# A change to a kernel

A Trainium2 kernel in raw Bass. Each change is traced through the code before it is run; then its result is given, and at the end why.

## The inputs

From the reference program:

~~~python
kernel_name = 'mk_flamingo_gated_d1_seqx_r4_7e94e8'
~~~

The reference program's inputs, by name, type and shape:

~~~text
x: float32 [4, 512, 512]
ctx_1024: float32 [4, 512, 256]
g_xattn: float32 [1]
g_ffn: float32 [1]
L0_xattn_Wq: float32 [128, 256]
L0_xattn_bq: float32 [128]
L0_xattn_Wk: float32 [128, 256]
L0_xattn_bk: float32 [128]
L0_ffn_gate_w: float32 [1408, 512]
L0_ffn_up_w: float32 [1408, 512]
L0_ffn_down_w: float32 [512, 1408]
L0_ffn_gate_s: float32 [1408]
L0_ffn_up_s: float32 [1408]
L0_ffn_down_s: float32 [512]
~~~

## The kernel

This version passes the check below. Parts that the changes do not touch are left out, as marked.

~~~python
import concourse.bass as bass
from concourse import mybir
from concourse.alu_op_type import AluOpType as ALU
from contextlib import ExitStack
P = 128
B, S, C, D, F = 4, 512, 256, 128, 1408
T = S // P
CT = C // P
NU = F // P
UW = 2 * T * P + S
EPS = 1e-5
HI, LO = 0, 1
Q, K = 0, 1
GATE, UP = 0, 1
WARM_UP = 8
DMA = 16
RAW = 2
CTX = 3
AHEAD = 3
EVENTS = [("unit", 1), ("unit", 2), ("unit", 3), ("unit", 4), ("unit", 5), ("turn", (0, 1)),
          ("unit", 6), ("turn", (2,)), ("unit", 7), ("turn", (3,)), ("unit", 8), ("unit", 9), ("unit", 10),
          ("unit", NU)]
LAST_EVENTS = [e for e in EVENTS if e[0] == "unit" and e[1] < NU]
NE = len(EVENTS)
NTURN = sum(e[0] == "turn" for e in EVENTS)
STATS_AFTER, NORM_AFTER, SHIFT_AFTER = 2, 4, 7
FLAG_BATCH, FLAG_TURN = 1, (2,)
def flamingo_kernel(nc, x, xT, ctxT, wqk, consts, wu, down_s, out):
    f32, f32r, i32 = mybir.dt.float32, mybir.dt.float32r, mybir.dt.int32
    ACT = mybir.ActivationFunctionType
    AX = mybir.AxisListType
    ds = bass.ds
    with ExitStack() as stack:
        def sb(name, shape, dt=f32):
            return stack.enter_context(nc.sbuf_tensor(name, shape, dt))
        def sem(name):
            return stack.enter_context(nc.semaphore(name))
        X = sb("X", [P, B * T, S])
        Whi = sb("Whi", [P, NU, UW], f32r)
        wraw = sb("wraw", [P, RAW, UW])
        actT = sb("actT", [P, 2, 2, T, S], f32r)
        mixT = sb("mixT", [P, 2, T, S], f32r)
        work = sb("work", [P, T, S])
        xraw = sb("xraw", [P, T, S])
        xn = sb("xn", [P, T, S])
        craw = sb("craw", [P, CTX, CT, S])
        dsb = sb("dsb", [P, S])
        ident = sb("ident", [P, P])
        ones = sb("ones", [P, 1])
        half = sb("half", [P, T])
# ... lines 51 to 65 left out
        rinv = sb("rinv", [P, T])
# ... lines 67 to 70 left out
        csp = [late[:, q * 2048:(q + 1) * 2048].rearrange("p (a c s) -> p a c s", a=2, c=CT) for q in range(2)]
# ... lines 72 to 78 left out
        scaled = xraw
        wlo = actT[:, 1, LO, :, :].rearrange("p k s -> p (k s)")
        def fl(ap):
            return ap.bitcast(f32)
        sc = stack.enter_context(nc.psum_tensor("sc", [P, T, S], f32))
        slot = stack.enter_context(nc.psum_tensor("slot", [P, T, S], f32))
        wqk_in, small_in, xt_in, dsb_in = (sem(n) for n in ("wqk_in", "small_in", "xt_in", "dsb_in"))
        ctx_in = [sem(f"ctx_in{b}") for b in range(B)]
        ctx0_half_in, ctx0_half_hi, ctx0_half_lo = (sem(n) for n in ("ctx0_half_in", "ctx0_half_hi", "ctx0_half_lo"))
# ... lines 88 to 91 left out
        wqk_hi, wqk_lo, ctx_hi = sem("wqk_hi"), sem("wqk_lo"), sem("ctx_hi")
        ctx_lo = [sem(f"ctx_lo{b}") for b in range(B)]
        proj_done, qk_hi, qk_lo = sem("proj_done"), sem("qk_hi"), sem("qk_lo")
        score_done, max_ready, exp_done, inv_ready, attn_ready = (sem(n) for n in (
            "score_done", "max_ready", "exp_done", "inv_ready", "attn_ready"))
        turned, turned_hi, turned_lo = sem("turned"), sem("turned_hi"), sem("turned_lo")
        xt_hi, xt_lo = sem("xt_hi"), sem("xt_lo")
        stats_raw, stats_ready, var_ready, rstd_ready, s1_ready, scale_ready = (sem(n) for n in (
            "stats_raw", "stats_ready", "var_ready", "rstd_ready", "s1_ready", "scale_ready"))
        mix_done, shifted, x1_added = sem("mix_done"), sem("shifted"), sem("x1_added")
        w_hi, w_checked, odd_summed, odd_total, flag_ready, dsb_ready = (sem(n) for n in (
            "w_hi", "w_checked", "odd_summed", "odd_total", "flag_ready", "dsb_ready"))
        stats2_raw, stats2_ready, var2_ready, rstd2_ready, shift2_ready, normed = (sem(n) for n in (
            "stats2_raw", "stats2_ready", "var2_ready", "rstd2_ready", "shift2_ready", "normed"))
        turned2, first_hi, first_lo = sem("turned2"), sem("first_hi"), sem("first_lo")
        slot_ready, slot_free, silu_done, hid_hi, hid_lo, next_hi = (sem(n) for n in (
            "slot_ready", "slot_free", "silu_done", "hid_hi", "hid_lo", "next_hi"))
        bank_done, out_free, y_ready, y_last, y_out = (sem(n) for n in (
            "bank_done", "out_free", "y_ready", "y_last", "y_out"))
        g_raw, g_wlo, g_stats, g_agg, g_var, g_rstd, g_norm, g_turned, g_thi, g_tlo = (sem(n) for n in (
            "g_raw", "g_wlo", "g_stats", "g_agg", "g_var", "g_rstd", "g_norm", "g_turned", "g_thi", "g_tlo"))
        g_gu, g_silu, g_hid, g_hhi, g_hlo, g_down, g_scaled, g_added, g_out = (sem(n) for n in (
            "g_gu", "g_silu", "g_hid", "g_hhi", "g_hlo", "g_down", "g_scaled", "g_added", "g_out"))
        block = stack.enter_context(nc.Block())
        def by_weights(eng, general, fast):
            eng.wait_ge(flag_ready, 1)
            some = eng.value_load(flag[0:1, 0:1], min_val=0, max_val=1)
            with eng.If(some > 0):
                general()
            with eng.Else():
                fast()
        def events(b):
            for j, (kind, what) in enumerate(LAST_EVENTS if b == B - 1 else EVENTS):
                yield kind, what, b * NE + 1 + j, (1 + j) % 2
        def proj_out(b, m):
            return sc[:, m, :] if b == B - 1 else slot[:, (2, 0, 2)[b] + m, :]
        def gate_up_weight(i, m, k):
            return Whi[:, i, (m * T + k) * P:(m * T + k + 1) * P]
        def down_weight(i):
            return Whi[:, i, 2 * T * P:UW]
        @block.sync
        def _(sp):
            def load_weights(u):
                if u >= RAW:
                    sp.wait_ge(w_checked, u - RAW + 1)
                sp.dma_start(wraw[:, u % RAW, :], wu[u]).then_inc(w_in[u % RAW], DMA)
            def load_xt(b):
                if b > 0:
                    sp.wait_ge(xt_lo, b * T)
                sp.dma_start(xraw[:, :, :].rearrange("p k l -> p (k l)"), xT[b]).then_inc(xt_in, DMA)
            def load_x(b):
                sp.dma_start(X[:, b * T:(b + 1) * T, :].rearrange("p t n -> p (t n)"), x[b]).then_inc(x_in[b], DMA)
            def load_context(b):
                if b == CTX:
                    sp.wait_ge(ctx_lo[0], 1)
                sp.dma_start(craw[:, b % CTX, :, :].rearrange("p c s -> p (c s)"), ctxT[b]).then_inc(ctx_in[b], DMA)
            sp.dma_start(wqraw, wqk).then_inc(wqk_in, DMA)
            sp.dma_start(small[:, :], consts).then_inc(small_in, DMA)
            load_context(1)
            load_context(2)
            load_xt(0)
            load_x(0)
            load_context(3)
            load_x(1)
            sp.dma_start(dsb[:, :], down_s.partition_broadcast(P)).then_inc(dsb_in, DMA)
            load_xt(1)
            load_weights(0)
            load_weights(1)
            load_x(2)
            load_x(3)
            load_xt(2)
            load_xt(3)
            for u in range(2, NU):
                load_weights(u)
            for b in range(B - 1):
                sp.wait_ge(y_ready, (b + 1) * T)
                sp.dma_start(out[b], scaled[:, :, :].rearrange("p t n -> p (t n)")).then_inc(y_out, DMA)
            def last_out():
                b = B - 1
                for t, done, count in ((0, y_ready, b * T + 1), (1, y_last, 1), (2, y_ready, b * T + 2), (3, y_last, 2)):
                    sp.wait_ge(done, count)
                    sp.dma_start(out[b][:, t * S:(t + 1) * S], scaled[:, t, :]).then_inc(y_out, DMA)
            def general():
                last_out()
                sp.wait_ge(y_out, (B - 1 + T) * DMA)
                with sp.Fori(0, B) as b:
                    for i in range(NU):
                        if i == 0:
                            sp.wait_ge(g_norm, b + 1)
                        else:
                            sp.wait_ge(g_wlo, b * NU + i)
                        sp.dma_start(wraw[:, 0, :], wu[i]).then_inc(g_raw, DMA)
                    sp.wait_ge(g_added, b + 1)
                    sp.dma_start(out[ds(b, 1)].rearrange("o p f -> (o p) f"),
                                 scaled[:, :, :].rearrange("p t n -> p (t n)")).then_inc(g_out, DMA)
                sp.wait_ge(g_out, B * DMA)
            def fast():
                last_out()
                sp.wait_ge(y_out, (B - 1 + T) * DMA)
            by_weights(sp, general, fast)
        @block.tensor
        def _(pe):
            MM = nc.tensor.matmul
            def project(b):
                w, ctx = wqs, csp[b % 2]
                if b == 0:
                    pe.wait_ge(ctx0_half_hi, 1)
                else:
                    pe.wait_ge(ctx_hi, b + 1)
                if b == 2:
                    pe.wait_ge(qk_lo, 2)
                if b == B - 1:
                    pe.wait_ge(exp_done, T + 2)
                for m in (Q, K):
                    steps = [(HI, HI, 0), (LO, HI, 0), (HI, HI, 1), (LO, HI, 1), (HI, LO, 0), (HI, LO, 1)]
                    for n, (wp, cp, c) in enumerate(steps):
                        if b == 0 and m == Q and (wp, n) == (LO, 1):
                            pe.wait_ge(wqk_lo, 1)
                        if b == 0 and m == Q and n == 2:
                            pe.wait_ge(ctx_hi, 1)
                        if b == 0 and m == Q and n == 4:
                            pe.wait_ge(ctx0_half_lo, 1)
                        if m == Q and n == (5 if b == 0 else 4):
                            pe.wait_ge(ctx_lo[b], 1)
                        last = MM(proj_out(b, m), w[:, wp, m, c, :], ctx[:, cp, c, :],
                                  start=(n == 0), stop=(n == len(steps) - 1))
                    last.then_inc(proj_done, 1)
            def scores(b):
                qk = qks[b % 2]
# ... lines 221 to 224 left out
                for t in range(T):
# ... lines 226 to 229 left out
                    MM(sc[:, t, :], qk[:, LO, Q, q], qk[:, HI, K, :], start=False, stop=False)
                    MM(sc[:, t, :], qk[:, HI, Q, q], qk[:, LO, K, :], start=False, stop=True).then_inc(score_done, 1)
            def turn(bank, src, k):
                for t in range(T):
                    last = nc.tensor.transpose(bank[:, t * P:(t + 1) * P], src[:, t, k * P:(k + 1) * P], ident[:, :])
                return last
            def turn_attention(b, h):
                pe.wait_ge(attn_ready, (b + 1) * T)
                if b == 0:
                    pe.wait_ge(qk_lo, 4 + 2 * h)
                else:
                    pe.wait_ge(x1_added, (b - 1) * T + 2 * h + 2)
                turn(slot[:, 2 * h, :], work, 2 * h)
                turn(slot[:, 2 * h + 1, :], work, 2 * h + 1).then_inc(turned, 1)
            def mix(b, t):
                if t == 0:
                    pe.wait_ge(turned_lo, 2 * b + 1)
                pe.wait_ge(xt_lo, b * T + t + 1)
                steps = [s for h in range(2) for s in
                         [(k, xp, HI) for k in (2 * h, 2 * h + 1) for xp in (HI, LO)] +
                         [(k, HI, LO) for k in (2 * h, 2 * h + 1)]]
                for n, (k, xp, ap) in enumerate(steps):
                    if t == 0 and n == 6:
                        pe.wait_ge(turned_hi, 2 * b + 2)
                    if t == 0 and n == 10:
                        pe.wait_ge(turned_lo, 2 * b + 2)
                    last = MM(slot[:, t, :], actT[:, 0, xp, k, t * P:(t + 1) * P], mixT[:, ap, k, :],
                              start=(n == 0), stop=(n == len(steps) - 1))
                last.then_inc(mix_done, 1)
            def gate_up(b, i, s):
                pe.wait_ge(w_hi, i % NU + 1)
                buf = (b + 1 + i // NU) % 2
                for m in (GATE, UP):
                    for k in range(T):
                        for ap in (HI, LO):
                            last = MM(sc[:, 2 * s + m, :], gate_up_weight(i % NU, m, k), actT[:, buf, ap, k, :],
                                      start=(k == 0 and ap == HI), stop=(k == T - 1 and ap == LO))
                last.then_inc(slot_ready, 1)
            def down_step(i, t, hp):
                return MM(slot[:, t, :], mixT[:, hp, i % T, t * P:(t + 1) * P], down_weight(i),
                          start=(i == 0 and hp == HI), stop=(i == NU - 1 and hp == LO))
            def down(b, i):
                pe.wait_ge(hid_lo, b * NU + i + 1)
                for t in range(T):
                    if i == 0 and b == 0:
                        pe.wait_ge(x1_added, (B - 1) * T + t + 1)
                    if i == 0 and b > 0:
                        pe.wait_ge(out_free, (b - 1) * T + t + 1)
                    for hp in (HI, LO):
                        last = down_step(i, t, hp)
                    if i == NU - 1:
                        last.then_inc(bank_done, 1)
            def downs_after(b, i):
                if b < B - 1 or i < NU - 3:
                    return [i - 1]
                return {NU - 3: [], NU - 2: [], NU - 1: [NU - 4, NU - 3]}[i]
            def last_downs(b):
                pe.wait_ge(hid_lo, (b + 1) * NU)
                for t in range(T):
                    for i in (NU - 2, NU - 1):
                        for hp in (HI, LO):
                            last = down_step(i, t, hp)
                    last.then_inc(bank_done, 1)
            pe.wait_ge(ident_ready, 2)
            for n in range(WARM_UP):
                MM(sc[:, 0, 0:P], ident[:, :], ident[:, :], start=True, stop=True)
            pe.wait_ge(wqk_hi, 1)
            project(0)
# ... lines 298 to 300 left out
            for b in range(B):
                turn_attention(b, 0)
                if b < B - 1:
                    scores(b + 1)
                else:
                    pe.wait_ge(first_hi, 2)
                    pe.wait_ge(first_lo, 2)
                    gate_up(0, 0, 0)
                turn_attention(b, 1)
                mix(b, 0)
                mix(b, 1)
                if b == 0:
                    project(3)
                mix(b, 2)
                if b == 2:
                    pe.wait_ge(exp_done, B * T)
                    pe.wait_ge(normed, T)
                    for k in range(T):
                        last = turn(sc[:, k, :], xn, k)
                        if k % 2:
                            last.then_inc(turned2, 1)
                mix(b, 3)
            for b in range(B):
                for kind, what, e, s in events(b):
                    if e >= 2:
                        pe.wait_ge(slot_free, e - 1)
                    if kind == "unit":
                        if what == NU:
# ... lines 329 to 332 left out
                    else:
                        for n, k in enumerate(what):
                            if k == 0:
                                pe.wait_ge(normed, (b + 2) * T)
                            last = turn(sc[:, 2 * s + n, :], xn, k)
                        last.then_inc(slot_ready, 1)
                        if b == FLAG_BATCH and what == FLAG_TURN:
                            pe.wait_ge(odd_summed, 1)
                            MM(sc[0:1, 2 * s + 1, 0:1], oddp[:, 0:1], ones[:, 0:1], start=True, stop=True).then_inc(odd_total, 1)
            last_downs(B - 1)
            def general():
                with pe.Fori(0, B) as b:
                    pe.wait_ge(g_norm, b + 1)
                    for k in range(T):
                        last = turn(sc[:, k, :], xn, k)
                    last.then_inc(g_turned, 1)
                    pe.wait_ge(g_tlo, b + 1)
                    for i in range(NU):
                        pe.wait_ge(g_wlo, b * NU + i + 1)
                        for m in (GATE, UP):
                            for k in range(T):
                                low = wlo_part(m, k)
                                MM(sc[:, m, :], gate_up_weight(i, m, k), actT[:, 0, HI, k, :], start=(k == 0), stop=False)
                                MM(sc[:, m, :], gate_up_weight(i, m, k), actT[:, 0, LO, k, :], start=False, stop=False)
                                last = MM(sc[:, m, :], low, actT[:, 0, HI, k, :], start=False, stop=(k == T - 1))
                        last.then_inc(g_gu, 1)
                        pe.wait_ge(g_hlo, b * NU + i + 1)
                        for t in range(T):
                            h = slice(t * P, (t + 1) * P)
                            MM(slot[:, t, :], mixT[:, HI, 0, h], down_weight(i), start=(i == 0), stop=False)
                            MM(slot[:, t, :], mixT[:, LO, 0, h], down_weight(i), start=False, stop=False)
                            last = MM(slot[:, t, :], mixT[:, HI, 0, h], wlo[:, 2 * T * P:UW], start=False, stop=(i == NU - 1))
                        last.then_inc(g_down, 1)
            def wlo_part(m, k):
                return wlo[:, (m * T + k) * P:(m * T + k + 1) * P]
            def fast():
                pe.nop()
            by_weights(pe, general, fast)
        @block.scalar
        def _(act):
            A = nc.scalar.activation
            def context_hi(b):
                act.wait_ge(ctx_in[b], DMA)
                if b > 1:
                    act.wait_ge(proj_done, 2 * (b - 1))
                A(csp[b % 2][:, HI, :, :], craw[:, b % CTX, :, :], ACT.Copy).then_inc(ctx_hi, 1)
            def project_hi(b, m):
                act.wait_ge(proj_done, 2 * b + m + 1)
                if b > 1:
                    act.wait_ge(score_done, (b - 1) * T)
                A(qks[b % 2][:, HI, m, :], proj_out(b, m), ACT.Identity, bias=bias[:, m:m + 1]).then_inc(qk_hi, 1)
            def exp(b, t):
                act.wait_ge(max_ready, b * T + t + 1)
                A(work[:, t, :], sc[:, t, :], ACT.Exp, bias=nmax[:, t:t + 1],
                  accum_out=rsum[:, t:t + 1]).then_inc(exp_done, 1)
            def divide(b, t):
                act.wait_ge(inv_ready, b * T + t + 1)
                A(work[:, t, :], work[:, t, :], ACT.Copy, scale=rinv[:, t:t + 1]).then_inc(attn_ready, 1)
            def turned_hi_half(b, h):
                k = 2 * h
                act.wait_ge(turned, 2 * b + h + 1)
                A(mixT[:, HI, k:k + 2, :], slot[:, k:k + 2, :], ACT.Copy).then_inc(turned_hi, 1)
            def x_hi(b, t):
                if t == 0:
                    act.wait_ge(xt_in, (b + 1) * DMA)
                if b > 0:
                    act.wait_ge(mix_done, (b - 1) * T + t + 1)
                cols = slice(t * P, (t + 1) * P)
                A(actT[:, 0, HI, :, cols], xraw[:, :, cols], ACT.Copy).then_inc(xt_hi, 1)
            def weights_hi(u):
                act.wait_ge(w_in[u % RAW], (u // RAW + 1) * DMA)
                A(Whi[:, u, :], wraw[:, u % RAW, :], ACT.Copy).then_inc(w_hi, 1)
            def norm(b):
                act.wait_ge(shift2_ready, b + 1)
                if b == 1:
                    act.wait_ge(turned2, 2)
                for t in range(T):
                    A(xn[:, t, :], X[:, b * T + t, :], ACT.Identity, bias=nb2[:, t:t + 1], scale=rs2[:, t:t + 1]).then_inc(normed, 1)
            def shift(b, t):
                act.wait_ge(scale_ready, b + 1)
                act.wait_ge(normed, b * T + t + 1)
                row = X[:, b * T + t, :]
                A(row, row, ACT.Identity, bias=nb[:, b * T + t:b * T + t + 1]).then_inc(shifted, 1)
            for c in range(CT):
                act.dma_start(craw[:, 0, c, :], ctxT[0][:, c * S:(c + 1) * S]).then_inc((ctx0_half_in, ctx_in[0])[c], DMA)
            act.wait_ge(wqk_in, DMA)
            A(wqs[:, HI, :, :, :].rearrange("p m c d -> p (m c d)"), wqraw, ACT.Copy).then_inc(wqk_hi, 1)
            for c in range(CT):
                act.wait_ge((ctx0_half_in, ctx_in[0])[c], DMA)
                A(csp[0][:, HI, c, :], craw[:, 0, c, :], ACT.Copy).then_inc((ctx0_half_hi, ctx_hi)[c], 1)
            context_hi(1)
            act.wait_ge(small_in, DMA)
            project_hi(0, Q)
            project_hi(0, K)
            A(tg[:, :], g2, ACT.Tanh).then_inc(tanh_ready, 1)
            context_hi(2)
            project_hi(1, Q)
            project_hi(1, K)
            for t in range(T):
                exp(0, t)
            project_hi(2, Q)
            x_hi(0, 0)
            project_hi(2, K)
            x_hi(0, 1)
            for b in range(B - 1):
                turned_hi_half(b, 0)
                if b == 0:
# ... lines 440 to 466 left out
            def silu(e, u, s):
                act.wait_ge(slot_ready, e + 1)
                A(silu_out[:, s, :], sc[:, 2 * s + GATE, :], ACT.Silu, scale=usc[:, GATE, u % NU:u % NU + 1]).then_inc(silu_done, 1)
            def hidden_hi(e, u, n):
                act.wait_ge(slot_free, e + 1)
                A(mixT[:, HI, (u % NU) % T, :], hid[:, n % 2, :], ACT.Copy).then_inc(hid_hi, 1)
# ... lines 473 to 493 left out
            def general():
                with act.Fori(0, B) as b:
                    act.wait_ge(g_turned, b + 1)
                    A(actT[:, 0, HI, :, :], sc[:, :, :], ACT.Copy).then_inc(g_thi, 1)
                    for i in range(NU):
                        act.wait_ge(g_gu, b * NU + i + 1)
                        A(silu_out[:, 0, :], sc[:, GATE, :], ACT.Silu, scale=usc[:, GATE, i:i + 1]).then_inc(g_silu, 1)
                        act.wait_ge(g_hid, b * NU + i + 1)
                        A(mixT[:, HI, 0, :], hid[:, 0, :], ACT.Copy).then_inc(g_hhi, 1)
            def fast():
                act.nop()
            by_weights(act, general, fast)
        @block.vector
        def _(dve):
            V = nc.vector
            def context_lo(b):
                dve.wait_ge(ctx_hi, b + 1)
                V.tensor_tensor(csp[b][:, LO, :, :], craw[:, b, :, :], fl(csp[b][:, HI, :, :]),
                                ALU.subtract).then_inc(ctx_lo[b], 1)
            def project_lo(b, m):
                dve.wait_ge(qk_hi, 2 * b + m + 1)
                V.scalar_tensor_tensor(out=qks[b % 2][:, LO, m, :], in0=proj_out(b, m), scalar=bias[:, m:m + 1],
                                       in1=fl(qks[b % 2][:, HI, m, :]), op0=ALU.add, op1=ALU.subtract).then_inc(qk_lo, 1)
            def row_max(b, t):
                dve.wait_ge(score_done, b * T + t + 1)
                V.tensor_reduce(nmax[:, t:t + 1], sc[:, t, :], AX.X, ALU.max, negate=True).then_inc(max_ready, 1)
            def inverse_sums(b, t, n):
                dve.wait_ge(exp_done, b * T + t + n)
                V.reciprocal(rinv[:, t:t + n], rsum[:, t:t + n]).then_inc(inv_ready, n)
            def row_stats(b, tiles):
                dve.wait_ge(x_in[b], DMA)
                for t in tiles:
                    V.bn_stats(st[:, t, :], X[:, b * T + t, :]).then_inc(stats_raw, 1)
            def mean_scale(b):
                dve.wait_ge(stats_raw, (b + 1) * T)
                for t in range(T):
                    V.bn_aggr(mv[:, t, :], st[:, t, :]).then_inc(stats_ready, 1)
                dve.wait_ge(stats_ready, (b + 1) * T)
                V.tensor_scalar(ve[:, :], mv[:, :, 1], EPS, None, ALU.add).then_inc(var_ready, 1)
            def mix_scale(b):
                dve.wait_ge(tanh_ready, 1)
                dve.wait_ge(rstd_ready, b + 1)
                r = slice(b * T, (b + 1) * T)
                V.tensor_scalar(s1[:, r], rs[:, :], tg[:, 0:1], None, ALU.mult).then_inc(s1_ready, 1)
                dve.wait_ge(s1_ready, b + 1)
                V.scalar_tensor_tensor(out=nb[:, r], in0=mv[:, :, 0], scalar=-1.0, in1=s1[:, r],
                                       op0=ALU.mult, op1=ALU.mult).then_inc(scale_ready, 1)
            def turned_lo_half(b, h):
                k = 2 * h
                dve.wait_ge(turned_hi, 2 * b + h + 1)
                V.tensor_tensor(mixT[:, LO, k:k + 2, :], slot[:, k:k + 2, :], fl(mixT[:, HI, k:k + 2, :]),
                                ALU.subtract).then_inc(turned_lo, 1)
            def x1(b, t):
                dve.wait_ge(mix_done, b * T + t + 1)
                row = X[:, b * T + t, :]
                V.scalar_tensor_tensor(out=row, in0=slot[:, t, :], scalar=s1[:, b * T + t:b * T + t + 1],
                                       in1=row, op0=ALU.mult, op1=ALU.add).then_inc(x1_added, 1)
            def row_stats2(b):
                dve.wait_ge(x1_added, (b + 1) * T)
                for t in range(T):
                    V.bn_stats(st2[:, t, :], X[:, b * T + t, :]).then_inc(stats2_raw, 1)
            def variance2(b):
                dve.wait_ge(stats2_raw, (b + 1) * T)
                for t in range(T):
                    V.bn_aggr(mv2[:, t, :], st2[:, t, :]).then_inc(stats2_ready, 1)
                dve.wait_ge(stats2_ready, (b + 1) * T)
                V.tensor_scalar(ve2[:, :], mv2[:, :, 1], EPS, None, ALU.add).then_inc(var2_ready, 1)
            def shift2(b):
                dve.wait_ge(rstd2_ready, b + 1)
                V.scalar_tensor_tensor(out=nb2[:, :], in0=mv2[:, :, 0], scalar=-1.0, in1=rs2[:, :],
                                       op0=ALU.mult, op1=ALU.mult).then_inc(shift2_ready, 1)
            def weights_check(u):
                dve.wait_ge(w_hi, u + 1)
                V.scalar_tensor_tensor(out=wraw[:, u % RAW, :], in0=wraw[:, u % RAW, :], scalar=1.0, in1=fl(Whi[:, u, :]),
                                       op0=ALU.mult, op1=ALU.not_equal, accum_out=odd[:, u:u + 1]).then_inc(w_checked, 1)
            dve.wait_ge(wqk_hi, 1)
            V.tensor_tensor(wqs[:, LO, :, :, :].rearrange("p m c d -> p (m c d)"), wqraw,
                            fl(wqs[:, HI, :, :, :].rearrange("p m c d -> p (m c d)")), ALU.subtract).then_inc(wqk_lo, 1)
            for c in range(CT):
                dve.wait_ge((ctx0_half_hi, ctx_hi)[c], 1)
                V.tensor_tensor(csp[0][:, LO, c, :], craw[:, 0, c, :], fl(csp[0][:, HI, c, :]),
                                ALU.subtract).then_inc((ctx0_half_lo, ctx_lo[0])[c], 1)
            context_lo(1)
            dve.wait_ge(small_in, DMA)
            project_lo(0, Q)
            project_lo(0, K)
            project_lo(1, Q)
            for t in range(T):
                row_max(0, t)
            project_lo(1, K)
            for t in range(T):
                inverse_sums(0, t, 1)
                dve.wait_ge(inv_ready, t + 1)
                V.tensor_scalar(work[:, t, :], work[:, t, :], rinv[:, t:t + 1], None, ALU.mult).then_inc(attn_ready, 1)
            project_lo(2, Q)
            project_lo(2, K)
            row_stats(0, range(T))
            mean_scale(0)
            for b in range(B - 1):
                turned_lo_half(b, 0)
                for t in range(T):
                    row_max(b + 1, t)
                turned_lo_half(b, 1)
                if b == 0:
                    mix_scale(0)
                row_stats(b + 1, (0,))
                x1(b, 0)
                inverse_sums(b + 1, 0, 2)
                row_stats(b + 1, (1,))
                inverse_sums(b + 1, 2, 2)
                row_stats(b + 1, (2, 3))
                x1(b, 1)
                mean_scale(b + 1)
                if b == 0:
                    project_lo(3, Q)
                    project_lo(3, K)
                if b == 1:
                    row_stats2(0)
                x1(b, 2)
# ... lines 613 to 615 left out
                if b == 2:
                    for h in range(2):
                        dve.wait_ge(first_hi, h + 1)
                        V.tensor_tensor(actT[:, 1, LO, 2 * h:2 * h + 2, :], sc[:, 2 * h:2 * h + 2, :],
                                        fl(actT[:, 1, HI, 2 * h:2 * h + 2, :]), ALU.subtract).then_inc(first_lo, 1)
                x1(b, 3)
                if b == 1:
# ... lines 623 to 628 left out
            weights_check(0)
            dve.wait_ge(dsb_in, DMA)
            V.tensor_scalar(dsb[:, :], dsb[:, :], tg[:, 1:2], None, ALU.mult).then_inc(dsb_ready, 1)
            def hidden(e, u, s, n):
                dve.wait_ge(silu_done, n + 1)
                V.scalar_tensor_tensor(out=hid[:, n % 2, :], in0=sc[:, 2 * s + UP, :], scalar=usc[:, UP, u % NU:u % NU + 1],
                                       in1=silu_out[:, s, :], op0=ALU.mult, op1=ALU.mult).then_inc(slot_free, 1)
            def hidden_lo(u, n):
                dve.wait_ge(hid_hi, n + 1)
                V.tensor_tensor(mixT[:, LO, (u % NU) % T, :], hid[:, n % 2, :], fl(mixT[:, HI, (u % NU) % T, :]),
                                ALU.subtract).then_inc(hid_lo, 1)
# ... lines 640 to 648 left out
            for b in range(B):
                last = b == B - 1
                turns = 0
                for kind, what, e, s in events(b):
# ... lines 653 to 669 left out
                    else:
                        turns += 1
                        if b == FLAG_BATCH and what == FLAG_TURN:
                            dve.wait_ge(odd_total, 1)
                            V.tensor_scalar(flag[:, :], sc[0:1, 2 * s + 1, 0:1], 0.0, None, ALU.is_gt).then_inc(flag_ready, 1)
                        dve.wait_ge(next_hi, b * NTURN + turns)
                        k, n = what[0], len(what)
                        V.tensor_tensor(actT[:, b % 2, LO, k:k + n, :], sc[:, 2 * s:2 * s + n, :],
                                        fl(actT[:, b % 2, HI, k:k + n, :]), ALU.subtract).then_inc(slot_free, 1)
                if b == 0:
                    dve.wait_ge(dsb_ready, 1)
                else:
                    dve.wait_ge(y_out, b * DMA)
                for t in range(T):
                    dve.wait_ge(bank_done, b * T + t + 1)
                    V.tensor_tensor(scaled[:, t, :], slot[:, t, :], dsb[:, :], ALU.mult).then_inc(out_free, 1)
                    if last and t % 2:
                        dve.wait_ge(out_free, b * T + t + 1)
                        dve.wait_ge(shifted, b * T + t + 1)
                        V.tensor_tensor(scaled[:, t, :], X[:, b * T + t, :], scaled[:, t, :], ALU.add).then_inc(y_last, 1)
            def general():
                dve.wait_ge(y_out, (B - 1 + T) * DMA)
                with dve.Fori(0, B) as b:
                    for t in range(T):
                        V.bn_stats(st2[:, t, :], Xrow(b, t)).then_inc(g_stats, 1)
                    dve.wait_ge(g_stats, b * T + T)
                    V.memset(ve2[:, :], 0.0)
                    for t in range(T):
                        V.bn_aggr(mv2[:, t, :], st2[:, t, :]).then_inc(g_agg, 1)
                    dve.wait_ge(g_agg, b * T + T)
                    V.tensor_scalar(ve2[:, :], mv2[:, :, 1], EPS, None, ALU.add).then_inc(g_var, 1)
                    dve.wait_ge(g_rstd, b + 1)
                    for t in range(T):
                        last = V.tensor_scalar(xn[:, t, :], Xrow(b, t), mv2[:, t, 0:1], rs2[:, t:t + 1], ALU.subtract, ALU.mult)
                    last.then_inc(g_norm, 1)
                    dve.wait_ge(g_thi, b + 1)
                    V.tensor_tensor(actT[:, 0, LO, :, :], sc[:, :, :], fl(actT[:, 0, HI, :, :]), ALU.subtract).then_inc(g_tlo, 1)
                    for i in range(NU):
                        dve.wait_ge(g_silu, b * NU + i + 1)
                        V.scalar_tensor_tensor(out=hid[:, 0, :], in0=sc[:, UP, :], scalar=usc[:, UP, i:i + 1],
                                               in1=silu_out[:, 0, :], op0=ALU.mult, op1=ALU.mult).then_inc(g_hid, 1)
                        dve.wait_ge(g_hhi, b * NU + i + 1)
                        V.tensor_tensor(mixT[:, LO, 0, :], hid[:, 0, :], fl(mixT[:, HI, 0, :]), ALU.subtract).then_inc(g_hlo, 1)
                    dve.wait_ge(g_down, b * NU + NU)
                    for t in range(T):
                        V.tensor_tensor(scaled[:, t, :], slot[:, t, :], dsb[:, :], ALU.mult).then_inc(g_scaled, 1)
                    dve.wait_ge(g_scaled, b * T + T)
                    for t in range(T):
                        last = V.tensor_tensor(scaled[:, t, :], Xrow(b, t), scaled[:, t, :], ALU.add)
                    last.then_inc(g_added, 1)
                    dve.wait_ge(g_out, b * DMA + DMA)
            def Xrow(b, t):
                return X[:, :, :].rearrange("p t n -> p (t n)")[:, ds(b * (T * S) + t * S, S)]
            def fast():
                dve.nop()
            by_weights(dve, general, fast)
        @block.gpsimd
        def _(pool):
            G = nc.gpsimd
            G.memset(half[:, :], -0.5).then_inc(const_set, 1)
            G.memset(ones[:, :], 1.0).then_inc(ident_ready, 1)
            G.memset(ident[:, :], 1.0).then_inc(ident_set, 1)
            pool.wait_ge(ident_set, 1)
            G.affine_select(out=ident[:, :], in_=ident[:, :], compare_op=ALU.is_equal, fill=0.0, base=0,
                            pattern=[[-1, P]], channel_multiplier=1).then_inc(ident_ready, 1)
            pool.wait_ge(const_set, 1)
            def x_lo(b, t):
                pool.wait_ge(xt_hi, b * T + t + 1)
                cols = slice(t * P, (t + 1) * P)
                G.tensor_tensor(actT[:, 0, LO, :, cols], xraw[:, :, cols], fl(actT[:, 0, HI, :, cols]),
                                ALU.subtract).then_inc(xt_lo, 1)
            def context_lo(b):
                pool.wait_ge(ctx_hi, b + 1)
                G.tensor_tensor(csp[b % 2][:, LO, :, :], craw[:, b % CTX, :, :], fl(csp[b % 2][:, HI, :, :]),
                                ALU.subtract).then_inc(ctx_lo[b], 1)
            def rstd(b):
                pool.wait_ge(var_ready, b + 1)
                G.tensor_tensor(rs[:, :], ve[:, :], half[:, :], ALU.pow).then_inc(rstd_ready, 1)
            def rstd2(b):
                pool.wait_ge(var2_ready, b + 1)
                G.tensor_tensor(rs2[:, :], ve2[:, :], half[:, :], ALU.pow).then_inc(rstd2_ready, 1)
            context_lo(2)
            x_lo(0, 0)
            x_lo(0, 1)
            rstd(0)
            x_lo(0, 2)
            x_lo(0, 3)
            context_lo(3)
            for b in range(B - 1):
                x_lo(b + 1, 0)
                rstd(b + 1)
                x_lo(b + 1, 1)
                x_lo(b + 1, 2)
                if b == 1:
                    rstd2(0)
                x_lo(b + 1, 3)
            rstd2(1)
            for b in range(B):
                if 0 < b < B - 1:
                    rstd2(b + 1)
                for t in range(T) if b < B - 1 else (0, 2):
                    pool.wait_ge(out_free, b * T + t + 1)
                    pool.wait_ge(shifted, b * T + t + 1)
                    G.tensor_tensor(scaled[:, t, :], X[:, b * T + t, :], scaled[:, t, :], ALU.add).then_inc(y_ready, 1)
            def general():
                with pool.Fori(0, B) as b:
                    pool.wait_ge(g_var, b + 1)
                    G.tensor_tensor(rs2[:, :], ve2[:, :], half[:, :], ALU.pow).then_inc(g_rstd, 1)
                    for i in range(NU):
                        pool.wait_ge(g_raw, b * (NU * DMA) + (i + 1) * DMA)
                        if i == 0:
                            pool.wait_ge(g_tlo, b + 1)
                        else:
                            pool.wait_ge(g_down, b * NU + i)
                        G.tensor_tensor(wlo[:, 0:UW], wraw[:, 0, :], fl(Whi[:, i, :]), ALU.subtract).then_inc(g_wlo, 1)
            def fast():
                pool.nop()
            by_weights(pool, general, fast)
def kernel(**inputs):
# ... lines 789 to 791 left out
    a = {k: np.asarray(v) for k, v in inputs.items()}
    def rows(w, tiles):
        return w.reshape(w.shape[0], tiles, P, -1).transpose(0, 2, 1, 3).reshape(w.shape[0], P, -1)
    def by_unit(w):
        return w.T.reshape(T, P, NU, P).transpose(2, 1, 0, 3).reshape(NU, P, T * P)
# ... lines 797 to 811 left out
    args = [nc.dram_tensor(k, v.shape, mybir.dt.from_np(v.dtype), kind="ExternalInput").ap() for k, v in arrays.items()]
    out = nc.dram_tensor("out", (B, P, T * S), mybir.dt.float32, kind="ExternalOutput").ap()
# ... lines 814 to 817 left out
~~~

## The check

Each version is built for the chip and then run in the instruction-level simulator with its race detector on. The run must end, and the outputs must be finite and agree with the reference within bounds. A version can fail by a data race, a semaphore race, a deadlock, NaN or inf, wrong values, a read of memory that it has not written, or a refusal by the build. The simulator fills memory that was never written with NaN and refuses most reads of bytes that still belong to an earlier tile. The race detector takes semaphore waits and drains, with what follows from them, as order. Queue order serves between TensorE's matmuls and transposes, except in the row-tile case below; on another engine it does not order a compute instruction's write after an earlier compute instruction's read, whatever the distance. It also counts as data races, when nothing orders them, two engines on one PSUM bank and 32-partition quadrant, reads included; two matmuls from different row tiles of one tiling mode into one bank and quadrant; and two Pool instructions in which different Q7 cores both read or both write the same 16 partitions, the cores being counted from each operand's start partition. A wait on an engine's compute instruction covers its earlier compute instructions. Most reads of SBUF or PSUM bytes last written under another tensor's name are refused, padding included.

## Change 1, to the kernel above

~~~diff
--- before.py
+++ after.py
@@ -23,6 +23,8 @@
 LAST_EVENTS = [e for e in EVENTS if e[0] == "unit" and e[1] < NU]
 NE = len(EVENTS)
 NTURN = sum(e[0] == "turn" for e in EVENTS)
+HALVES = (slice(0, S // 2), slice(S // 2, S))
+NOUT = B - 1 + T + 1
 STATS_AFTER, NORM_AFTER, SHIFT_AFTER = 2, 4, 7
 FLAG_BATCH, FLAG_TURN = 1, (2,)
 def flamingo_kernel(nc, x, xT, ctxT, wqk, consts, wu, down_s, out):
@@ -168,12 +170,18 @@
                 sp.dma_start(out[b], scaled[:, :, :].rearrange("p t n -> p (t n)")).then_inc(y_out, DMA)
             def last_out():
                 b = B - 1
-                for t, done, count in ((0, y_ready, b * T + 1), (1, y_last, 1), (2, y_ready, b * T + 2), (3, y_last, 2)):
-                    sp.wait_ge(done, count)
+                for t in (0, 1):
+                    sp.wait_ge(y_ready, b * T + t + 1)
                     sp.dma_start(out[b][:, t * S:(t + 1) * S], scaled[:, t, :]).then_inc(y_out, DMA)
+                sp.wait_ge(y_last, 1)
+                sp.dma_start(out[b][:, 2 * S:3 * S], scaled[:, 2, :]).then_inc(y_out, DMA)
+                for n, half in enumerate(HALVES):
+                    sp.wait_ge(y_last, n + 2)
+                    sp.dma_start(out[b][:, (T - 1) * S + half.start:(T - 1) * S + half.stop],
+                                 scaled[:, T - 1, half]).then_inc(y_out, DMA)
             def general():
                 last_out()
-                sp.wait_ge(y_out, (B - 1 + T) * DMA)
+                sp.wait_ge(y_out, NOUT * DMA)
                 with sp.Fori(0, B) as b:
                     for i in range(NU):
                         if i == 0:
@@ -187,7 +195,7 @@
                 sp.wait_ge(g_out, B * DMA)
             def fast():
                 last_out()
-                sp.wait_ge(y_out, (B - 1 + T) * DMA)
+                sp.wait_ge(y_out, NOUT * DMA)
             by_weights(sp, general, fast)
         @block.tensor
         def _(pe):
@@ -241,21 +249,21 @@
                     pe.wait_ge(x1_added, (b - 1) * T + 2 * h + 2)
                 turn(slot[:, 2 * h, :], work, 2 * h)
                 turn(slot[:, 2 * h + 1, :], work, 2 * h + 1).then_inc(turned, 1)
-            def mix(b, t):
-                if t == 0:
-                    pe.wait_ge(turned_lo, 2 * b + 1)
-                pe.wait_ge(xt_lo, b * T + t + 1)
-                steps = [s for h in range(2) for s in
-                         [(k, xp, HI) for k in (2 * h, 2 * h + 1) for xp in (HI, LO)] +
-                         [(k, HI, LO) for k in (2 * h, 2 * h + 1)]]
-                for n, (k, xp, ap) in enumerate(steps):
-                    if t == 0 and n == 6:
-                        pe.wait_ge(turned_hi, 2 * b + 2)
-                    if t == 0 and n == 10:
-                        pe.wait_ge(turned_lo, 2 * b + 2)
-                    last = MM(slot[:, t, :], actT[:, 0, xp, k, t * P:(t + 1) * P], mixT[:, ap, k, :],
-                              start=(n == 0), stop=(n == len(steps) - 1))
-                last.then_inc(mix_done, 1)
+            def mix(b, tiles):
+                for h in range(2):
+                    steps = [(k, xp, HI) for k in (2 * h, 2 * h + 1) for xp in (HI, LO)] + [(k, HI, LO) for k in (2 * h, 2 * h + 1)]
+                    for t in tiles:
+                        if t == 0:
+                            pe.wait_ge((turned_lo, turned_hi)[h], 2 * b + 1 + h)
+                        if h == 0:
+                            pe.wait_ge(xt_lo, b * T + t + 1)
+                        for n, (k, xp, ap) in enumerate(steps):
+                            if t == 0 and h == 1 and n == 4:
+                                pe.wait_ge(turned_lo, 2 * b + 2)
+                            last = MM(slot[:, t, :], actT[:, 0, xp, k, t * P:(t + 1) * P], mixT[:, ap, k, :],
+                                      start=(h == 0 and n == 0), stop=(h == 1 and n == len(steps) - 1))
+                        if h == 1:
+                            last.then_inc(mix_done, 1)
             def gate_up(b, i, s):
                 pe.wait_ge(w_hi, i % NU + 1)
                 buf = (b + 1 + i // NU) % 2
@@ -265,9 +273,9 @@
                             last = MM(sc[:, 2 * s + m, :], gate_up_weight(i % NU, m, k), actT[:, buf, ap, k, :],
                                       start=(k == 0 and ap == HI), stop=(k == T - 1 and ap == LO))
                 last.then_inc(slot_ready, 1)
-            def down_step(i, t, hp):
-                return MM(slot[:, t, :], mixT[:, hp, i % T, t * P:(t + 1) * P], down_weight(i),
-                          start=(i == 0 and hp == HI), stop=(i == NU - 1 and hp == LO))
+            def down_step(i, t, hp, cols=slice(0, S)):
+                return MM(slot[:, t, cols], mixT[:, hp, i % T, t * P:(t + 1) * P], down_weight(i)[:, cols],
+                          start=(i == 0 and hp == HI), stop=(i == NU - 1 and hp == LO and cols.stop == S))
             def down(b, i):
                 pe.wait_ge(hid_lo, b * NU + i + 1)
                 for t in range(T):
@@ -282,13 +290,23 @@
             def downs_after(b, i):
                 if b < B - 1 or i < NU - 3:
                     return [i - 1]
-                return {NU - 3: [], NU - 2: [], NU - 1: [NU - 4, NU - 3]}[i]
+                return {NU - 3: [], NU - 2: [], NU - 1: [NU - 4]}[i]
             def last_downs(b):
-                pe.wait_ge(hid_lo, (b + 1) * NU)
-                for t in range(T):
-                    for i in (NU - 2, NU - 1):
+                a, y, z = NU - 3, NU - 2, NU - 1
+                order = [(0, a), (0, y), (1, a), (0, z), (1, y), (1, z), (2, a), (2, y), (2, z)]
+                waited = 0
+                for t, i in order:
+                    if i > waited:
+                        pe.wait_ge(hid_lo, b * NU + i + 1)
+                        waited = i
+                    for hp in (HI, LO):
+                        last = down_step(i, t, hp)
+                    if i == z:
+                        last.then_inc(bank_done, 1)
+                for half in HALVES:
+                    for i in (a, y, z):
                         for hp in (HI, LO):
-                            last = down_step(i, t, hp)
+                            last = down_step(i, T - 1, hp, half)
                     last.then_inc(bank_done, 1)
             pe.wait_ge(ident_ready, 2)
             for n in range(WARM_UP):
@@ -307,11 +325,10 @@
                     pe.wait_ge(first_lo, 2)
                     gate_up(0, 0, 0)
                 turn_attention(b, 1)
-                mix(b, 0)
-                mix(b, 1)
+                mix(b, (0, 1))
                 if b == 0:
                     project(3)
-                mix(b, 2)
+                mix(b, (2,))
                 if b == 2:
                     pe.wait_ge(exp_done, B * T)
                     pe.wait_ge(normed, T)
@@ -319,7 +336,7 @@
                         last = turn(sc[:, k, :], xn, k)
                         if k % 2:
                             last.then_inc(turned2, 1)
-                mix(b, 3)
+                mix(b, (3,))
             for b in range(B):
                 for kind, what, e, s in events(b):
                     if e >= 2:
@@ -417,9 +434,8 @@
                 act.dma_start(craw[:, 0, c, :], ctxT[0][:, c * S:(c + 1) * S]).then_inc((ctx0_half_in, ctx_in[0])[c], DMA)
             act.wait_ge(wqk_in, DMA)
             A(wqs[:, HI, :, :, :].rearrange("p m c d -> p (m c d)"), wqraw, ACT.Copy).then_inc(wqk_hi, 1)
-            for c in range(CT):
-                act.wait_ge((ctx0_half_in, ctx_in[0])[c], DMA)
-                A(csp[0][:, HI, c, :], craw[:, 0, c, :], ACT.Copy).then_inc((ctx0_half_hi, ctx_hi)[c], 1)
+            act.wait_ge(ctx_in[0], DMA)
+            A(csp[0][:, HI, 1, :], craw[:, 0, 1, :], ACT.Copy).then_inc(ctx_hi, 1)
             context_hi(1)
             act.wait_ge(small_in, DMA)
             project_hi(0, Q)
@@ -430,6 +446,7 @@
             project_hi(1, K)
             for t in range(T):
                 exp(0, t)
+            divide(0, 3)
             project_hi(2, Q)
             x_hi(0, 0)
             project_hi(2, K)
@@ -520,6 +537,9 @@
             def inverse_sums(b, t, n):
                 dve.wait_ge(exp_done, b * T + t + n)
                 V.reciprocal(rinv[:, t:t + n], rsum[:, t:t + n]).then_inc(inv_ready, n)
+            def divide(b, t):
+                dve.wait_ge(inv_ready, b * T + t + 1)
+                V.tensor_scalar(work[:, t, :], work[:, t, :], rinv[:, t:t + 1], None, ALU.mult).then_inc(attn_ready, 1)
             def row_stats(b, tiles):
                 dve.wait_ge(x_in[b], DMA)
                 for t in tiles:
@@ -566,6 +586,8 @@
                 dve.wait_ge(w_hi, u + 1)
                 V.scalar_tensor_tensor(out=wraw[:, u % RAW, :], in0=wraw[:, u % RAW, :], scalar=1.0, in1=fl(Whi[:, u, :]),
                                        op0=ALU.mult, op1=ALU.not_equal, accum_out=odd[:, u:u + 1]).then_inc(w_checked, 1)
+            dve.wait_ge(ctx0_half_in, DMA)
+            V.tensor_copy(csp[0][:, HI, 0, :], craw[:, 0, 0, :]).then_inc(ctx0_half_hi, 1)
             dve.wait_ge(wqk_hi, 1)
             V.tensor_tensor(wqs[:, LO, :, :, :].rearrange("p m c d -> p (m c d)"), wqraw,
                             fl(wqs[:, HI, :, :, :].rearrange("p m c d -> p (m c d)")), ALU.subtract).then_inc(wqk_lo, 1)
@@ -581,28 +603,30 @@
             for t in range(T):
                 row_max(0, t)
             project_lo(1, K)
-            for t in range(T):
-                inverse_sums(0, t, 1)
-                dve.wait_ge(inv_ready, t + 1)
-                V.tensor_scalar(work[:, t, :], work[:, t, :], rinv[:, t:t + 1], None, ALU.mult).then_inc(attn_ready, 1)
+            inverse_sums(0, 0, 2)
+            divide(0, 0)
+            divide(0, 1)
+            inverse_sums(0, 2, 2)
+            divide(0, 2)
             project_lo(2, Q)
             project_lo(2, K)
-            row_stats(0, range(T))
-            mean_scale(0)
             for b in range(B - 1):
                 turned_lo_half(b, 0)
                 for t in range(T):
                     row_max(b + 1, t)
                 turned_lo_half(b, 1)
                 if b == 0:
+                    row_stats(0, range(T))
+                    mean_scale(0)
+                inverse_sums(b + 1, 0, 2)
+                row_stats(b + 1, (0,))
+                inverse_sums(b + 1, 2, 2)
+                if b == 0:
                     mix_scale(0)
-                row_stats(b + 1, (0,))
                 x1(b, 0)
-                inverse_sums(b + 1, 0, 2)
-                row_stats(b + 1, (1,))
-                inverse_sums(b + 1, 2, 2)
-                row_stats(b + 1, (2, 3))
+                row_stats(b + 1, (1, 2))
                 x1(b, 1)
+                row_stats(b + 1, (3,))
                 mean_scale(b + 1)
                 if b == 0:
                     project_lo(3, Q)
@@ -680,15 +704,27 @@
                     dve.wait_ge(dsb_ready, 1)
                 else:
                     dve.wait_ge(y_out, b * DMA)
-                for t in range(T):
-                    dve.wait_ge(bank_done, b * T + t + 1)
-                    V.tensor_tensor(scaled[:, t, :], slot[:, t, :], dsb[:, :], ALU.mult).then_inc(out_free, 1)
-                    if last and t % 2:
-                        dve.wait_ge(out_free, b * T + t + 1)
+                if not last:
+                    for t in range(T):
+                        dve.wait_ge(bank_done, b * T + t + 1)
+                        V.tensor_tensor(scaled[:, t, :], slot[:, t, :], dsb[:, :], ALU.mult).then_inc(out_free, 1)
+                else:
+                    def down_scaled(n, t, cols=slice(0, S)):
+                        dve.wait_ge(bank_done, b * T + n + 1)
+                        V.tensor_tensor(scaled[:, t, cols], slot[:, t, cols], dsb[:, cols], ALU.mult).then_inc(out_free, 1)
+                    def x1_joined(n, t, cols=slice(0, S)):
+                        dve.wait_ge(out_free, b * T + n + 1)
                         dve.wait_ge(shifted, b * T + t + 1)
-                        V.tensor_tensor(scaled[:, t, :], X[:, b * T + t, :], scaled[:, t, :], ALU.add).then_inc(y_last, 1)
+                        V.tensor_tensor(scaled[:, t, cols], X[:, b * T + t, cols], scaled[:, t, cols], ALU.add).then_inc(y_last, 1)
+                    down_scaled(0, 0)
+                    down_scaled(1, 1)
+                    down_scaled(2, 2)
+                    x1_joined(2, 2)
+                    for n, half in enumerate(HALVES):
+                        down_scaled(3 + n, 3, half)
+                        x1_joined(3 + n, 3, half)
             def general():
-                dve.wait_ge(y_out, (B - 1 + T) * DMA)
+                dve.wait_ge(y_out, NOUT * DMA)
                 with dve.Fori(0, B) as b:
                     for t in range(T):
                         V.bn_stats(st2[:, t, :], Xrow(b, t)).then_inc(g_stats, 1)
@@ -751,10 +787,10 @@
             context_lo(2)
             x_lo(0, 0)
             x_lo(0, 1)
-            rstd(0)
+            context_lo(3)
             x_lo(0, 2)
             x_lo(0, 3)
-            context_lo(3)
+            rstd(0)
             for b in range(B - 1):
                 x_lo(b + 1, 0)
                 rstd(b + 1)
@@ -767,7 +803,7 @@
             for b in range(B):
                 if 0 < b < B - 1:
                     rstd2(b + 1)
-                for t in range(T) if b < B - 1 else (0, 2):
+                for t in range(T) if b < B - 1 else (0, 1):
                     pool.wait_ge(out_free, b * T + t + 1)
                     pool.wait_ge(shifted, b * T + t + 1)
                     G.tensor_tensor(scaled[:, t, :], X[:, b * T + t, :], scaled[:, t, :], ALU.add).then_inc(y_ready, 1)
~~~

### Trace

1. The diff, in order.
- `HALVES`, `NOUT`: column halves of S=512; NOUT = 3+4+1 = 8.
- sp `last_out`: waits on `y_ready`/`y_last`, five DMAs out of `scaled`; `y_out` totals in sp and in dve `general`.
- pe `mix(b, tiles)`: slot banks 0..3, actT[0], mixT; semaphores turned_lo, turned_hi, xt_lo, mix_done.
- `down_step` takes `cols`; `downs_after` and `last_downs` are reordered over slot banks, hid_lo, bank_done.
- act: the csp[0] HI c=0 copy is gone, `divide(0, 3)` added.
- dve: `divide`, the c=0 HI copy, new order of inverse_sums/row_stats/mean_scale/x1, and a new last-batch tail on slot, scaled, out_free, y_last.
- pool: context_lo(3) and rstd(0) move; last-batch tiles become (0,1).

2. Context half 0. Can anything read csp[0] HI c=0 before dve writes it? dve runs `V.tensor_copy(csp[0][:, HI, 0, :], craw[:, 0, 0, :]).then_inc(ctx0_half_hi, 1)` after `ctx0_half_in`. pe starts project(0) with `pe.wait_ge(ctx0_half_hi, 1)`, and the dve subtract waits for the same semaphore. act waits `ctx_in[0]`, which is the DMA of c=1, the part it copies. load_context(3) overwrites craw[:,0] after `ctx_lo[0]`, a dve increment later than the copy and itself after ctx_hi>=1, so both readers are finished. context_hi(2) rewrites csp[0] after proj_done>=2, which follows pe's waits on all four parts. The operands are SBUF on both sides, legal for the engine. Closed.

3. Softmax divide of batch 0. act runs exp(0,0..3), then `act.wait_ge(inv_ready, b * T + t + 1)` with 4. dve: inverse_sums(0,0,2) needs exp_done>=2 and brings inv_ready to 2; divide(0,0) waits 1, divide(0,1) waits 2; inverse_sums(0,2,2) needs exp_done>=4 and gives 4. No wait points back at an act instruction after divide(0,3), so no cycle. attn_ready now has two incrementing engines: 3 from dve and 1 from act. Could an increment of batch 1 fill the 4? Batch 1's divides need inv_ready>=5, hence exp_done>=6, hence scores(1), which pe issues after `pe.wait_ge(attn_ready, (b + 1) * T)` has seen 4. So only these four can meet it. The rewrite of rinv in inverse_sums(1,...) waits on exp_done>=6, a later act instruction than divide(0,3). Fine.

4. Stats on dve, b=0. New order: turned_lo_half(0,1), row_stats(0), mean_scale(0), inverse_sums(1,0,2), row_stats(1,(0,)), inverse_sums(1,2,2), mix_scale(0), x1(0,0), row_stats(1,(1,2)), x1(0,1), row_stats(1,(3,)), mean_scale(1). st[:,0] is rewritten after bn_aggr read it; `dve.wait_ge(stats_ready, (b + 1) * T)` with 4 stands between. mv is rewritten by mean_scale(1) after wait stats_raw>=8, whose last increment is later than mix_scale(0), so the nb read is covered. ve: mix_scale waited rstd_ready>=1. x1(0,0) reads s1 after `s1_ready`. For b=1,2 the same chain holds with larger counts; the later mix_scale calls are in left-out lines.

5. Does delaying x1(b,0) behind exp_done (b+2)*T make a cycle? exp needs max_ready, given by row_max earlier on dve, and none of its printed waits needs x1. Pool's rstd(0) now follows context_lo(3), x_lo(0,2), x_lo(0,3), which wait on ctx_hi>=4 and xt_hi>=3,4. The place of context_hi(3) on act is left out; no cycle shows in the printed lines.

6. mix(b,(0,1)). h=0,t=0: waits turned_lo>=2b+1, xt_lo>=b*T+1, six matmuls with start at n=0 into bank 0. h=0,t=1: xt_lo>=b*T+2, bank 1. h=1,t=0: turned_hi>=2b+2, at n=4 turned_lo>=2b+2, stop, mix_done. h=1,t=1 likewise. The two open groups are in different 2 KiB banks, so neither start clears the other's bits. x_lo(b,1) does not depend on x1(b,0): for b>=1 it sits behind rstd(b), whose mean_scale(b) is in dve's previous trip. mix 2 and 3 run with h=0 then h=1 in one bank each. Closed.

7. Last downs, b=3, NU=11. The event loop now leaves 8, 9, 10; `downs_after` gives [7] at unit 10. mixT slots are 0, 1, 2, with no later writer in the fast path. The order is (0,8),(0,9),(1,8),(0,10),(1,9),(1,10),(2,8),(2,9),(2,10); hid_lo waits are 42, 43, 44. bank_done reaches 13, 14, 15. Each step occurs once per bank, so the sums are whole.

8. Then bank 3. `for half in HALVES:` runs six matmuls `last_down_step` style as `down_step(i, T - 1, hp, half)` on slot[:,3,0:256], `last.then_inc(bank_done, 1)` giving 16, then at once six more on slot[:,3,256:512], giving 17. The slot tensor is [P, T, S] in f32, and 512 x 4 bytes is 2048 bytes, so slot[:,3,:] is exactly one bank, and both halves lie in it on all four quadrants.

9. What does dve do at 16? `down_scaled(3 + n, 3, half)` with n=0 executes `dve.wait_ge(bank_done, b * T + n + 1)` = 12+3+1 = 16, then `V.tensor_tensor(scaled[:, t, cols], slot[:, t, cols], ...)` reading slot[:,3,0:256]. Is there any pe wait between its increment to 16 and the first matmul on columns 256:512? In `last_downs` there is none; hid_lo was last waited before (0,10). Does dve wait for 17 before the read? Only the n=1 half does. So pe's write of bank 3 and dve's read of bank 3 are unordered. The columns are disjoint, but the Trainium skill's PSUM page says that a TensorE write and a VectorE read in one bank x quadrant collide even on disjoint columns, and asks for guarding by bank. The check counts it as a data race too.

10. Correction to step 8: the call is plainly `down_step(i, T - 1, hp, half)`; no other name is involved. The first half carries no stop, and its values are complete nonetheless.

11. The tail's counts. out_free for n=0..4: 13..17; x1_joined waits 15, 16, 17. y_last: 1, 2, 3, matching sp's 1 and n+2 = 2, 3. Pool's y_ready 13 and 14 match sp. DMAs: 3 + 2 + 1 + 2 = 8 = NOUT. `half` is rebound only locally in sp, pe and dve functions; pool still uses the tensor. Sound.

12. Weighing: everything before the tail appears ordered and complete. The fault found is on bank 3 of slot, where pe's second-half matmuls and dve's first-half read have no edge between them on any schedule. The forecast is a PSUM bank conflict reported as a data race.

Verdict before the run: it fails with a data race (chance of passing: 4 in 100).

### Result

The version failed with a data race.

~~~text
PsumBankConflict: PSUM bank conflict (core 0): DVE READ(slot) and the earlier PE WRITE(slot) both use PSUM bank 7, partitions 0-31, and nothing orders them: the earlier instruction is PE instruction #1487 and engine DVE is only synchronized with PE instructions through #1481.
Prior Instruction I-1926 :  PE Matmult out=[dt.float32@slot_set+1792:[[2048, 128], [1, 256]]] in=[dt.float32r@Whi_set+16640:[[16896, 128], [1, 256]], dt.float32r@mixT_set+3456:[[4096, 128], [1, 128]]] start_tensor_calc=False stop_tensor_calc=True tile_size=(128, 128) tile_position=(0, 0)  update:S[bank_done]++1
Current Instruction I-3506 : DVE TensorTensor wait:S[bank_done]>=16 out=[dt.float32@xraw_set+1536:[[2048, 128], [1, 256]]] in=[dt.float32@slot_set+1536:[[2048, 128], [1, 256]], dt.float32@dsb_set:[[512, 128], [1, 256]]] op=AluOpType.mult  update:S[out_free]++1
~~~

## Trying a fix

Step 9 found it. PE #1487, I-1926, ends the matmuls on columns 256:512 (slot+1792); DVE I-3506 reads slot+1536 after `bank_done` 16, which covers PE only through #1481. DVE must wait for 17, the count that ends the bank's last group.

~~~diff
--- before.py
+++ after.py
@@ -721,4 +721,5 @@
                     down_scaled(2, 2)
                     x1_joined(2, 2)
+                    dve.wait_ge(bank_done, b * T + T + 1)
                     for n, half in enumerate(HALVES):
                         down_scaled(3 + n, 3, half)
~~~

With b = 3 the added wait asks for 17, PE's last `bank_done` increment, so both half reads follow every write to bank 3 and the stop. `last_downs` waits on nothing that DVE does after this point, so no cycle arises. The halved scaling, adds and output DMAs keep their counts. What remains is a fault hidden in the last few instructions, which the trace's recount of `out_free`, `y_last` and `y_out` makes unlikely. Chance of passing: 93 in 100.

The patched version passed the check.

The run confirms that waiting for 17 orders both half reads of bank 3 after the last write to it; the patched version was not run on a chip. The patch cures the fault. It gives up the overlap of the first half's scaling, add and output DMA with the second half's matmuls, while separate column outputs stay. The waits for 16 and 17 in `down_scaled` are now redundant.

## Why change 1 failed

The deciding rule is on the Trainium skill's PSUM page and in the check: two engines on one bank and quadrant must be ordered, even at disjoint columns. Before the change, `last_downs` incremented `bank_done` once per bank, after its last matmul, and dve read the bank after that count. By that page's measurements, a TensorE write and a VectorE read that overlap in time there raise `PSUM_COLLISION`, and colliding reads mostly get wrong data. This kernel on a chip is not run.

The trace in hindsight. The forecast before the run of change 1 was right. Step 9 decided it, after step 8 put both halves in one bank. Step 8 is false in `last_down_step`: no such name exists, the call is `down_step(i, T - 1, hp, half)`, as step 10 corrected. The recounted values hold: `hid_lo` 42, 43, 44, `bank_done` 13 to 17, `out_free` waits 15, 16, 17, and eight DMAs. Steps 4 and 5 left the later `mix_scale` calls and the place of `context_hi(3)` to left-out lines. The patched version leaves the context, softmax, statistics and `mix` hunks as they were and passes, which settles those doubts for the check only.

To carry over. When a matmul output is split by columns so that another engine can start on the first part, check whether both parts lie in one 2 KiB PSUM bank. If they do, the accesses have to be ordered by bank, for example by making the reader wait for the last write to the bank, or each part needs its own bank.
